# A change to a kernel

A Trainium2 kernel in raw Bass. Each change is traced through the code before it is run; then its result is given, and at the end why.

## The inputs

From the reference program:

~~~python
kernel_name = 'mk_xattn_ffn_d4_seqx_r8_3d7530'
~~~

The reference program's inputs, by name, type and shape:

~~~text
x: float32 [64, 64, 128]
ctx_1024: float32 [64, 64, 128]
L0_xattn_Wq: float32 [128, 128]
L0_xattn_bq: float32 [128]
L0_xattn_Wk: float32 [128, 128]
L0_xattn_bk: float32 [128]
L0_xattn_Wv: float32 [128, 128]
L0_xattn_bv: float32 [128]
L0_xattn_Wo: float32 [128, 128]
L0_xattn_bo: float32 [128]
L0_ffn_router_w: float32 [8, 128]
L0_ffn_expert_w1: float32 [8, 512, 128]
L0_ffn_expert_b1: float32 [8, 512]
L0_ffn_expert_w2: float32 [8, 128, 512]
L0_ffn_expert_b2: float32 [8, 128]
L1_xattn_Wq: float32 [128, 128]
L1_xattn_bq: float32 [128]
L1_xattn_Wk: float32 [128, 128]
L1_xattn_bk: float32 [128]
L1_xattn_Wv: float32 [128, 128]
L1_xattn_bv: float32 [128]
L1_xattn_Wo: float32 [128, 128]
L1_xattn_bo: float32 [128]
L1_ffn_router_w: float32 [16, 128]
L1_ffn_router_b: float32 [16]
L1_ffn_w1: float32 [16, 128, 512]
L1_ffn_b1: float32 [16, 512]
L1_ffn_w2: float32 [16, 512, 128]
L1_ffn_b2: float32 [16, 128]
L2_xattn_igate_w: float32 [8, 384]
L2_xattn_igate_b: float32 [8]
L2_xattn_fgate_w: float32 [8, 384]
L2_xattn_fgate_b: float32 [8]
L2_xattn_out_w: float32 [128]
L2_ffn_Wr: float32 [8, 128]
L2_ffn_W1: float32 [8, 128, 512]
L2_ffn_b1: float32 [8, 512]
L2_ffn_W2: float32 [8, 512, 128]
L2_ffn_b2: float32 [8, 128]
L2_ffn_fw1: float32 [128, 512]
L2_ffn_fb1: float32 [512]
L2_ffn_fw2: float32 [512, 128]
L2_ffn_fb2: float32 [128]
L3_xattn_Wq: float32 [128, 128]
L3_xattn_bq: float32 [128]
L3_xattn_Wk: float32 [128, 128]
L3_xattn_bk: float32 [128]
L3_xattn_Wv: float32 [128, 128]
L3_xattn_bv: float32 [128]
L3_xattn_Wo: float32 [128, 128]
L3_xattn_bo: float32 [128]
L3_ffn_w1: float32 [512, 128]
L3_ffn_conv_w: float32 [512, 1, 3]
L3_ffn_conv_b: float32 [512]
L3_ffn_w2: float32 [128, 512]
~~~

## The kernel

This version passes the check below. Parts that the changes do not touch are left out, as marked.

~~~python
import numpy as np
from contextlib import ExitStack
import concourse.bass as bass
from concourse import mybir
FP32 = mybir.dt.float32
BF16 = mybir.dt.bfloat16
F16 = mybir.dt.float16
I32 = mybir.dt.int32
U32 = mybir.dt.uint32
ALU = mybir.AluOpType
ACT = mybir.ActivationFunctionType
AX = mybir.AxisListType
B, S, C = 64, 64, 128
TOK = B * S
P = 128
TILES = TOK // P
GT = 4
GROUP = GT * P
NG = TILES // GT
PAIRS = GT
LN_EPS = 1e-5
FF = 512
FK = FF // P
# ... lines 24 to 26 left out
        self.engine, self.sem, self.n = engine, sem, 0
# ... lines 28 to 35 left out
class Kit:
    def __init__(self, nc, A, ctx):
# ... lines 38 to 43 left out
        self.normed = nc.dram_tensor("normed_rows", (TOK, C), FP32, kind="Internal").ap()
# ... lines 45 to 47 left out
        self.ident = sb("identity", [P, P])
# ... lines 49 to 57 left out
def scoped(nc, stack, tag):
    sb = lambda name, shape, dt=FP32: stack.enter_context(nc.sbuf_tensor(f"{tag}_{name}", shape, dt))
    ps = lambda name, shape, dt=FP32: stack.enter_context(nc.psum_tensor(f"{tag}_{name}", shape, dt))
# ... lines 61 to 66 left out
    def sem(name):
        taken.append(nc.alloc_semaphore(name=f"{tag}_{name}"))
        return taken[-1]
# ... lines 70 to 83 left out
class Inputs:
    def __init__(self, kit, sem):
        self.kit, self.ident_in, self.loaded = kit, sem("ident_in"), sem("loaded")
        self.x_in = [sem(f"x_in{g}") for g in range(NG)]
    def load_x(self, sp, groups):
        x = self.kit.A["x"].rearrange("(t p) c -> p t c", p=P)
        for g in groups:
            sp.dma_start(self.kit.X[:, g * GT:(g + 1) * GT, :], x[:, g * GT:(g + 1) * GT, :]).then_inc(self.x_in[g], 16)
    def load_constants(self, sp):
        kit, A = self.kit, self.kit.A
# ... lines 94 to 98 left out
        kit, nc = self.kit, self.kit.nc
# ... lines 100 to 102 left out
class Fetched:
    RING = 2 * GT
    def __init__(self, kit, tag, sb, sem):
        self.kit, self.nc, self.rows_there = kit, kit.nc, MOES[tag].tiles * P
        self.rows = sb("rows", [P, self.RING, TOP_K, C])
        self.halved, self.added = sem("halved"), sem("added")
        self.here = [sem(f"here{i}") for i in range(self.RING)]
    def fetch(self, pool, f):
        slot = f % self.RING
        if f >= self.RING:
            pool.wait_ge(self.added, (f - self.RING) // 2 + 1)
# ... lines 114 to 117 left out
    def add(self, v, pair):
        X = self.kit.X
        for k in range(TOP_K):
            for f in (2 * pair, 2 * pair + 1):
                slot = f % self.RING
                if k == 0:
                    v.wait_ge(self.here[slot], 16 * TOP_K * (f // self.RING + 1))
                ins = self.nc.vector.scalar_tensor_tensor(X[:, f, :], self.rows[:, slot, k, :], self.kit.gate[:, k, f:f + 1], X[:, f, :], ALU.mult, ALU.add)
            if k == 0:
                ins.then_inc(self.halved, 1)
                v.wait_ge(self.halved, pair + 1)
        ins.then_inc(self.added, 1)
def mha(kit, tag, experts=None, ahead=None, ternary=None):
    nc, A = kit.nc, kit.A
    H, DH = 16, C // 16
# ... lines 133 to 139 stand in the diff
        W = {n: sb(n, [C, C]) for n in ("Wq", "Wk", "Wv", "Wo")}
        bias = {n: sb(n, [C, 1]) for n in ("bq", "bk", "bv")}
        bo = sb("bo", [P, C])
        cT = [sb(f"cT{i}", [C, GROUP]) for i in range(2)]
        stats, mv, var, rstd, shift = sb("stats", [P, GT, 6]), sb("mv", [P, GT, 2]), sb("var", [P, GT]), sb("rstd", [P, GT]), sb("shift", [P, GT])
        xn, xnT = sb("xn", [P, GT, C]), sb("xnT", [C, GROUP])
        QT, KT = [sb(f"QT{i}", [C, GROUP]) for i in range(2)], [sb(f"KT{i}", [C, GROUP]) for i in range(2)]
        Km, V2 = [sb(f"Km{i}", [C, NB, HH, S]) for i in range(2)], sb("V2", [P, V_RING * NB, HP, VW])
        D, PT = [sb(f"D{i}", [P, H * S]) for i in range(2)], sb("PT", [P, H * S])
        mx, rs = sb("mx", [P, 2, H]), sb("rs", [P, 2, HP, 2])
        O, OT = [sb(f"O{i}", [P, HP, 2, DH]) for i in range(2)], sb("OT", [C, P])
        ysb = [sb(f"ysb{i}", [P, C]) for i in range(2)]
# ... lines 152 to 158 stand in the diff
        s_ps, mx_ready, d_ready, t_ps, pT_ready, o_ps, rs_ready, o_ready, oT_ps, oT_ready, y_ps, y_out, y_added = (
            sem(n) for n in "s_ps mx_ready d_ready t_ps pT_ready o_ps rs_ready o_ready oT_ps oT_ready y_ps y_out y_added".split())
        X = kit.X
        results = Fetched(kit, experts, sb, sem) if experts else None
        inputs = None if experts else Inputs(kit, sem)
        weights = TernaryWeights(kit, *ternary, sb, sem) if ternary else None
        WEIGH_AT = GT
# ... lines 166 to 171 stand in the diff
            if inputs:
                inputs.load_x(sp, range(1))
            def context(g):
                s = g % 2
# ... lines 176 to 178 left out
            def keys(g):
                s = g % 2
                if g < 2:
                    sp.wait_ge(keys_blank[g], 1)
# ... lines 183 to 199 stand in the diff
                    inputs.load_constants(sp)
                if ahead and 2 <= g < 2 + PARTS:
                    load_experts(kit, sp, ahead, g - 2, PARTS)
            sp.wait_ge(rest_in, 16 * 6)
# ... lines 204 to 206 left out
        def _(pool):
            def roots(g):
                pool.wait_ge(var_ready, g + 1)
                if g >= 1:
                    pool.wait_ge(xn_ready, g)
                nc.gpsimd.tensor_tensor(rstd[:, :], var[:, :], kit.minus_half[:, :], ALU.pow).then_inc(rstd_ready, 1)
            def add_bias(g):
                pool.wait_ge(rest_in, 16 * 6)
                pool.wait_ge(xn_ready, g + 1)
                x = X[:, g * GT:(g + 1) * GT, :]
                nc.gpsimd.tensor_tensor(x, x, bo[:, :].unsqueeze(1).to_broadcast([P, GT, C]), ALU.add).then_inc(bo_added, 1)
            def add_y(j):
                pool.wait_ge(bo_added, j // GT + 1)
# ... lines 220 to 234 stand in the diff
                    add_y(n - 3)
                if inputs and n == 2 * GT:
                    inputs.lay_out(pool)
                if weights and 0 <= n - WEIGH_AT < weights.SPLIT:
                    weights.split_bias(pool, n - WEIGH_AT)
        @block.scalar
        def _(act):
            def copy_y(j):
# ... lines 243 to 245 left out
                nc.scalar.activation(ysb[j % 2][:, :], p_y[:, P:P + C], ACT.Copy).then_inc(y_out, 1)
            def exponential(j, h):
# ... lines 248 to 250 left out
                nc.scalar.activation(PT[:, h * 512:(h + 1) * 512], p_t[:, :], ACT.Exp, scale=SCALE).then_inc(pT_ready, 1)
            def turned(j):
                act.wait_ge(oT_ps, j + 1)
                if j >= 1:
                    act.wait_ge(y_ps, j)
                nc.scalar.activation(OT[:, :], p_y[:, 0:P], ACT.Identity, bias=bias["bv"][:, :]).then_inc(oT_ready, 1)
# ... lines 257 to 263 stand in the diff
                    act.wait_ge(v_blank, 3)
                act.wait_ge(v_ps, g + 1)
                if g >= V_RING:
                    act.wait_ge(o_ps, GT * (g - V_RING) + GT)
                slots = V2[:, g % V_RING * NB:(g % V_RING + 1) * NB].rearrange("p (t e) i c -> p t e i c", e=2)
                for e in range(2):
                    for a in range(2):
# ... lines 271 to 293 stand in the diff
                act.dma_start(W[n][:, :], A[f"{tag}_{n}"]).then_inc(rest_in, 16)
            for n in ("bq", "bv"):
                act.dma_start(bias[n][:, :], A[f"{tag}_{n}"].rearrange("(c a) -> c a", a=1)).then_inc(rest_in, 16)
            act.dma_start(bo[:, :], A[f"{tag}_bo"].rearrange("(a c) -> a c", a=1).to_broadcast([P, C])).then_inc(rest_in, 16)
            if weights:
                weights.load(act)
            act.wait_ge(k_in, 16 * 2)
# ... lines 301 to 323 stand in the diff
            by_head = lambda j: p_s[j % 2][:, :].rearrange("p (h k) -> p h k", k=S)
            def largest(j):
                v.wait_ge(s_ps, j + 1)
                nc.vector.tensor_reduce(mx[:, j % 2, :], by_head(j), AX.X, ALU.max).then_inc(mx_ready, 1)
            def subtract(j):
# ... lines 329 to 331 left out
                nc.vector.tensor_tensor(D[j % 2][:, :].rearrange("p (h k) -> p h k", k=S), by_head(j),
                                        mx[:, j % 2, :].unsqueeze(2).to_broadcast([P, H, S]), ALU.subtract).then_inc(d_ready, 1)
            def inverse_sums(j):
                v.wait_ge(o_ps, j + 1)
                nc.vector.reciprocal(rs[:, j % 2, :, :], po[:, :, 2 * DH:VW]).then_inc(rs_ready, 1)
            def weighted(j):
# ... lines 338 to 340 left out
                nc.vector.tensor_tensor(O[j % 2][:, :, :, :], po[:, :, 0:2 * DH].rearrange("p i (a c) -> p i a c", c=DH),
                                        rs[:, j % 2, :, :].unsqueeze(3).to_broadcast([P, HP, 2, DH]), ALU.mult).then_inc(o_ready, 1)
            def statistics(g):
                if inputs:
                    v.wait_ge(inputs.x_in[g], 16)
                else:
                    v.wait_ge(results.added, 2 * g + 2)
# ... lines 348 to 351 left out
                if g >= 1:
                    v.wait_ge(shift_ready, g)
# ... lines 354 to 360 left out
            def shifts(g):
                v.wait_ge(rstd_ready, g + 1)
                if g >= 1:
                    v.wait_ge(xn_ready, g)
                nc.vector.scalar_tensor_tensor(shift[:, :], mv[:, :, 0], -1.0, rstd[:, :], ALU.mult, ALU.mult).then_inc(shift_ready, 1)
            def blank_keys(i):
                nc.vector.memset(Km[i][:, :, :, :], 0.0).then_inc(keys_blank[i], 1)
            if inputs:
                nc.vector.memset(kit.minus_half[:, :], -0.5)
            else:
                blank_keys(0)
            nc.vector.memset(V2[:, :, :, :], 0.0).then_inc(v_blank, 1)
            v.wait_ge(v_blank, 1)
# ... lines 374 to 381 stand in the diff
                    inverse_sums(n - 1)
                if weights and n == WEIGH_AT + weights.SUMMED:
                    weights.mean(v, p_o)
                if tile(n + 1):
# ... lines 386 to 400 stand in the diff
        def _(pe):
# ... lines 402 to 408 stand in the diff
                for b in range(2):
                    for r in range(2):
                        half = slice(r * S, (r + 1) * S)
                        ins = nc.tensor.matmul(p_s[j % 2][b * S:(b + 1) * S, r * 512:(r + 1) * 512], QT[g % 2][half, t * P + b * S:t * P + (b + 1) * S],
                                               Km[g % 2][half, t * 2 + b], start=True, stop=True)
                ins.then_inc(s_ps, 1)
            def weigh(j):
                g, t = j // GT, j % GT
                if t == 0:
                    pe.wait_ge(v_ready, g + 1)
                if j >= 1:
                    pe.wait_ge(o_ready, j)
                if weights and j + 1 == WEIGH_AT + weights.SUMMED:
                    weights.total(pe, p_o)
                for h in range(2):
                    pe.wait_ge(pT_ready, 2 * j + h + 1)
                    for i in range(4 * h, 4 * h + 4):
                        for b in range(2):
                            ins = nc.tensor.matmul(p_o[b * S:(b + 1) * S, i * VW:(i + 1) * VW], PT[:, i * P + b * S:i * P + (b + 1) * S],
                                                   V2[:, g % V_RING * NB + t * 2 + b, i, :], start=True, stop=True)
                ins.then_inc(o_ps, 1)
            def output(j):
                pe.wait_ge(oT_ready, j + 1)
                nc.tensor.matmul(p_y[:, P:P + C], OT[:, :], W["Wo"][:, :], start=True, stop=True).then_inc(y_ps, 1)
            def turn(j, h):
# ... lines 434 to 436 left out
                for i in range(4):
                    ins = nc.tensor.transpose(p_t[:, i * P:(i + 1) * P], D[j % 2][:, (4 * h + i) * P:(4 * h + i + 1) * P], kit.ident[:, :])
                ins.then_inc(t_ps, 1)
            def turn_back(j):
                pe.wait_ge(o_ready, j + 1)
                if j >= 1:
                    pe.wait_ge(y_out, j)
# ... lines 444 to 450 stand in the diff
                if g == 0:
                    pe.wait_ge(rest_in, 16 * 6)
                pe.wait_ge(kT_ready, g + 1)
                for t in range(GT):
                    ins = nc.tensor.matmul(p_j[:, t * C:(t + 1) * C], cT[g % 2][:, t * P:(t + 1) * P], W["Wv"][:, :], start=True, stop=True)
                ins.then_inc(v_ps, 1)
# ... lines 457 to 470 stand in the diff
                    scores(n + 1)
                if tile(n - 1):
# ... lines 473 to 490 stand in the diff
    def __init__(self, routed, cap, fallback, gates):
        self.routed, self.cap, self.fallback, self.gates = routed, cap, fallback, gates
        self.experts = routed + fallback
        most = TOK * TOP_K // P + self.experts - 1
# ... lines 495 to 504 left out
        kit.W1, kit.W2 = sb("w1", [C, E, FF]), sb("w2", [P, E, FK, C])
        kit.B1, kit.B2 = sb("b1", [P, E, FK]), sb("b2", [P, E, C])
        mix()
        moe(kit, tag)
def load_experts(kit, engine, tag, part=0, parts=1):
    A, E = kit.A, MOES[tag].experts
    some = slice(part * E // parts, (part + 1) * E // parts)
# ... lines 512 to 518 left out
def moe(kit, tag):
    nc = kit.nc
    with ExitStack() as st:
# ... lines 522 to 525 left out
        r.kept, r.weight, r.spread, r.spill = sb("kept", [P, 2, TILES]), sb("weight", [P, 2, TILES]), sb("spread", [P, TILES, MOES[tag].routed]), sb("spill", [P, TILES])
# ... lines 527 to 539 left out
def router(kit, tag, r):
    nc, A, m = kit.nc, kit.A, MOES[tag]
    E = m.routed
    with ExitStack() as st:
        sb, ps, sem = scoped(nc, st, tag + "_r")
# ... lines 545 to 549 left out
        xn, xnT = sb("xn", [P, TILES, C]), [sb(f"xnT{i}", [C, GROUP]) for i in range(2)]
        top_i = sb("top_i", [P, TILES, 8], U32)
        p_x, p_l = [ps(f"p_x{i}", [P, GROUP]) for i in range(2)], [ps(f"p_l{i}", [P, 512]) for i in range(2)]
        weights, halves_set, dve, var_ready, rstd_ready, shift_ready = (
            sem(n) for n in "weights halves_set dve var_ready rstd_ready shift_ready".split())
        xn_ready, xT_ps, xnT_ready, logits_ps, lg_read, topped, kept = (
            sem(n) for n in "xn_ready xT_ps xnT_ready logits_ps lg_read topped kept".split())
# ... lines 557 to 561 left out
        part = lambda q: slice(q * PART, (q + 1) * PART)
        @block.sync
        def _(sp):
            sp.dma_start(wr[:, :], A[f"{tag}_router_w"]).then_inc(weights, 16)
            sp.dma_start(br[:, :], A[f"{tag}_router_b"].rearrange("(a c) -> a c", a=1).to_broadcast([P, E])).then_inc(weights, 16)
            for g in range(NG):
                sp.wait_ge(xn_ready, g + 1)
                sp.dma_start(kit.normed[g * GROUP:(g + 1) * GROUP, :].rearrange("(t p) c -> p t c", p=P), xn[:, g * GT:(g + 1) * GT, :]).then_inc(kept, 16)
            sp.wait_ge(kept, 16 * NG)
# ... lines 571 to 578 left out
        def _(pe):
            pe.wait_ge(weights, N_WEIGHTS)
            for g in range(NG + 1):
                if g < NG:
                    pe.wait_ge(xn_ready, g + 1)
                    if g >= 2:
                        pe.wait_ge(xnT_ready, g - 1)
                    for j in range(GT):
                        ins = nc.tensor.transpose(p_x[g % 2][:, j * P:(j + 1) * P], xn[:, g * GT + j, :], kit.ident[:, :])
                    ins.then_inc(xT_ps, 1)
                if g >= 1:
                    t = (g - 1) % 2
                    pe.wait_ge(xnT_ready, g)
                    if g >= 3:
                        pe.wait_ge(lg_read, g - 2)
                    for j in range(GT):
                        ins = nc.tensor.matmul(p_l[t][:, j * E:(j + 1) * E], xnT[t][:, j * P:(j + 1) * P], wr[:, :], start=True, stop=True)
                    ins.then_inc(logits_ps, 1)
        @block.scalar
        def _(act):
            for g in range(NG + 1):
                if g < NG:
                    act.wait_ge(shift_ready, g * GT // PART + 1)
                    for t in range(g * GT, (g + 1) * GT):
                        ins = nc.scalar.activation(xn[:, t, :], X[:, t, :], ACT.Identity, bias=shift[:, t:t + 1], scale=rstd[:, t:t + 1])
                    ins.then_inc(xn_ready, 1)
                if g >= 1:
                    t = (g - 1) % 2
                    act.wait_ge(xT_ps, g)
                    if g >= 3:
                        act.wait_ge(logits_ps, g - 2)
                    nc.scalar.activation(xnT[t][:, :], p_x[t][:, :], ACT.Copy).then_inc(xnT_ready, 1)
        @block.vector
        def _(v):
            def center(q):
                v.wait_ge(rstd_ready, q + 1)
                nc.vector.scalar_tensor_tensor(shift[:, part(q)], mv[:, part(q), 0], -1.0, rstd[:, part(q)], ALU.mult, ALU.mult).then_inc(shift_ready, 1)
# ... lines 616 to 634 left out
            for g in range(NG):
                tiles = slice(g * GT, (g + 1) * GT)
# ... lines 637 to 645 left out
            index(NG - 1).then_inc(topped, 1)
            v.wait_ge(topped, 2 * NG)
            nc.vector.tensor_copy(r.chosen[:, :, :], top_i[:, :, 0:TOP_K]).then_inc(topped, 1)
            v.wait_ge(topped, 2 * NG + 1)
def plan(kit, tag, r):
    nc, m = kit.nc, MOES[tag]
    E, R, T = m.experts, m.routed, TILES
    with ExitStack() as st:
        sb, ps, sem = scoped(nc, st, tag + "_p")
# ... lines 655 to 658 left out
        ex, pr, kp, open_ = r.spread, r.weight, r.kept, r.open
        sl, over = sb("sl", [P, 2, T]), sb("over", [P, T])
        at = [pos, tot]
# ... lines 662 to 667 left out
        dve, counted, exps, asked = sem("dve"), sem("counted"), sem("exps"), sem("asked")
# ... lines 669 to 676 left out
        def _(pe):
            for n in range(ROUNDS):
                pe.wait_ge(asked, n + 1)
# ... lines 680 to 684 left out
        def _(v):
# ... lines 686 to 706 left out
            if not m.fallback:
                tt(both[:, :, :], M[0][:, :, :], M[1][:, :, :], ALU.add).then_inc(asked, 1)
# ... lines 709 to 717 left out
            else:
                c.step(tt(row[:, 0:R, :], M[0][:, 0:R, :], M[1][:, 0:R, :], ALU.add))
                for e in range(E):
                    if e < R:
                        tt(both[:, e, :], row[:, e, :], open_[:, :], ALU.mult).then_inc(asked, 1)
                    else:
                        ts(both[:, e, :], open_[:, :], -1.0, 1.0, ALU.mult, ALU.add).then_inc(asked, 1)
# ... lines 725 to 747 left out
            for k in range(TOP_K):
                c.done(nc.vector.tensor_reduce(kp[:, k, :], M[k][:, :, :].rearrange("p e t -> p t e"), AX.X, ALU.add))
                c.done(tt(at[k][:, :, :], M[k][:, :, :], row[:, :, :], ALU.mult))
            c.sync()
            for k in range(TOP_K):
                c.done(nc.vector.tensor_reduce(sl[:, k, :], at[k][:, :, :].rearrange("p e t -> p t e"), AX.X, ALU.add))
# ... lines 754 to 767 left out
def gates(kit, tag, r, v, done):
# ... lines 769 to 771 left out
    ex, pr, kp, open_, es, den = r.spread, r.weight, r.kept, r.open, r.sum, r.den
# ... lines 773 to 798 left out
def list_tokens(kit, tag, r):
    nc, T = kit.nc, MOES[tag].tiles
    Q = GT * TOP_K
    with ExitStack() as st:
        sb, ps, sem = scoped(nc, st, tag + "_l")
# ... lines 804 to 809 left out
        def _(v):
            for n in range(NG):
# ... lines 812 to 821 left out
            v.wait_ge(summed, NG)
# ... lines 823 to 825 left out
        def _(pe):
            for n in range(NG):
                pe.wait_ge(rows_ready, n + 1)
                pe.wait_ge(tokens_ready, n + 1)
                for q in range(Q):
                    ins = nc.tensor.matmul(p_rows[:, 0:T], at_row[n % 2][:, :, q], token_at[n % 2][:, :, q],
                                           start=(n == 0 and q == 0), stop=(n == NG - 1 and q == Q - 1))
                ins.then_inc(summed, 1)
def run_experts(kit, tag, r):
    nc, m = kit.nc, MOES[tag]
    T, D = m.tiles, 4
    with ExitStack() as st:
        sb, ps, sem = scoped(nc, st, tag + "_e")
# ... lines 839 to 848 left out
        def experts_of(engine, first, n):
            inside = [i for i in range(first, first + n) if 0 <= i < T] if isinstance(first, int) else None
            tiles = r.tile_expert[0:1, bass.ds(first, n)] if inside is None else r.tile_expert[0:1, inside[0]:inside[-1] + 1]
            _, found = nc.values_load_multi_w_load_instructions(
                tiles, engines=[engine.engine], min_val=0, max_val=m.experts - 1,
                skip_runtime_bounds_check_because="a count of experts held to at most the last one when it is made")
# ... lines 855 to 889 left out
        def _(act):
            act.wait_ge(*experts)
            def step(n, s, expert, u, live, after):
                if live(n + 3):
                    if after(n + 3, D):
                        act.wait_ge(h_ps, n)
                    nc.scalar.activation(w1[(s + 3) % D][:, :], kit.W1[:, bass.ds(expert[u], 1), :].squeeze(1), ACT.Copy).then_inc(w1_ready, 1)
# ... lines 897 to 924 left out
        def _(pe):
            pe.wait_ge(*experts)
            def step(n, s, expert, u, live, after):
# ... lines 928 to 935 left out
                if live(n + 2):
# ... lines 937 to 939 left out
                    nc.tensor.transpose(p_x[s % 2][:, 0:P], xin[:, (s + 2) % D, :], kit.ident[:, :]).then_inc(x_ps, 1)
# ... lines 941 to 949 left out
class Results:
    def __init__(self, kit, tag, sb, sem):
        self.kit, self.nc, self.rows_there = kit, kit.nc, MOES[tag].tiles * P
        self.rows, self.where = ([sb(f"{n}{i}", shape, dt) for i in range(2)] for n, shape, dt in (
            ("rows", [P, GT, TOP_K, C], FP32), ("where", [P, GT, TOP_K], I32)))
        self.staged, self.halved, self.added = sem("staged"), sem("halved"), sem("added")
# ... lines 956 to 958 left out
    def add(self, v, g, s, live):
        nc, X = self.nc, self.kit.X
        for k in range(TOP_K):
            for j in range(GT):
                if k == 0:
                    v.wait_ge(self.here[s][j], 16 * (g - s) + 32)
                t = bass.ds(g * GT + j, 1)
                x = X[:, t, :].squeeze(1)
                ins = nc.vector.scalar_tensor_tensor(x, self.rows[s][:, j, k, :], self.kit.gate[:, k, t], x, ALU.mult, ALU.add)
            if k == 0:
                ins.then_inc(self.halved, 1)
                v.wait_ge(self.halved, g + 1)
        ins.then_inc(self.added, 1)
        v.wait_ge(self.added, g + 1)
        if live(g + 2):
            self.stage(g + 2, s)
        self.kit.passed(v)
    def fetch(self, pool, g, s, after):
        pool.wait_ge(self.staged, g + 1)
        if after(g, 2):
            pool.wait_ge(self.added, g - 1)
# ... lines 980 to 985 left out
def attention(kit, tag, experts, ahead):
    nc, A = kit.nc, kit.A
    SCALE = C ** -0.5
    NB = GROUP // S
    with ExitStack() as st:
        sb, ps, sem = scoped(nc, st, tag)
        w = {n: sb(n, [C, C]) for n in ("Wq", "Wk", "Wv", "Wo")}
        bias = {n: sb(n, [C, 1]) for n in ("bq", "bk", "bv")}
# ... lines 994 to 996 left out
        xn = [sb(f"xn{i}", [P, GT, C]) for i in range(2)]
        xnT = sb("xnT", [C, TOK])
        QT, KT, V = ([sb(f"{n}{i}", shape) for i in range(2)] for n, shape in (("QT", [C, GROUP]), ("KT", [C, GROUP]), ("V", [S, NB * C])))
# ... lines 1000 to 1003 left out
        kv_in, rest_in, dve, var_ready, std_ready, rstd_ready = (sem(n) for n in ("kv_in", "rest_in", "dve", "var_ready", "std_ready", "rstd_ready"))
# ... lines 1005 to 1010 left out
        results = Results(kit, experts, sb, sem)
# ... lines 1012 to 1016 left out
        def _(sp):
            for n in ("Wk", "Wv"):
                sp.dma_start(w[n][:, :], A[f"{tag}_{n}"]).then_inc(kv_in, 16)
            for n in ("Wq", "Wo"):
                sp.dma_start(w[n][:, :], A[f"{tag}_{n}"]).then_inc(rest_in, 16)
            for n in bias:
                sp.dma_start(bias[n][:, :], A[f"{tag}_{n}"].rearrange("(c a) -> c a", a=1)).then_inc(rest_in, 16)
            sp.wait_ge(bo_cleared, 1)
            sp.dma_start(bo[0:1, :], A[f"{tag}_bo"].rearrange("(a c) -> a c", a=1)).then_inc(rest_in, 16)
# ... lines 1026 to 1040 left out
        def _(act):
            act.wait_ge(rest_in, 96)
            LOADS = (0, 1, 4, 5, 6, 7)
            def step(n, s, live, after):
# ... lines 1045 to 1055 left out
                if live(n):
# ... lines 1057 to 1059 left out
                    nc.scalar.activation(V[s][:, :], p_v[0:S, :], ACT.Copy).then_inc(v_ready, 1)
                if live(n + 1):
                    act.wait_ge(xT_ps, n + 2)
                    nc.scalar.activation(xnT[:, group(n + 1)], p_x[:, :], ACT.Copy).then_inc(xnT_ready, 1)
                if live(n - 1):
                    act.wait_ge(t_ps, n)
                    nc.scalar.activation(PT[:, :], p_st[0:S, :], ACT.Copy).then_inc(pT_ready, 1)
                if live(n + 1):
                    act.wait_ge(q_ps, n + 2)
                    if after(n + 1, 2):
                        act.wait_ge(s_ps, n)
                    nc.scalar.activation(QT[t][:, :], p_q[:, :], ACT.Identity, bias=bias["bq"][:, :]).then_inc(qT_ready, 1)
            run(act, step)
        @block.vector
        def _(v):
# ... lines 1075 to 1079 left out
            v.wait_ge(rest_in, 96)
            tt, ts = nc.vector.tensor_tensor, nc.vector.tensor_scalar
            def step(n, s, live, after):
# ... lines 1083 to 1104 left out
                if live(n):
# ... lines 1106 to 1108 left out
                    ts(KT[s][:, :], p_k[:, :], bias["bk"][:, :], None, ALU.add).then_inc(kT_ready, 1)
# ... lines 1110 to 1116 left out
                if live(n - 2):
# ... lines 1118 to 1120 left out
                    nc.vector.scalar_tensor_tensor(aT[:, :], p_a[:, :], bias["bv"][:, :], xnT[:, group(m)], ALU.add, ALU.add).then_inc(a_ready, 1)
                if live(n + 2):
# ... lines 1123 to 1125 left out
                    if after(n + 2, 2):
                        v.wait_ge(xT_ps, n + 1)
                    for j in range(GT):
                        ins = ts(xn[s][:, j, :], x(j), mv[:, j, 0:1], rstd[:, j:j + 1], ALU.subtract, ALU.mult)
                    ins.then_inc(xn_ready, 1)
# ... lines 1131 to 1137 left out
        def _(pe):
            pe.sem_inc(y_ps, 1)
            pe.wait_ge(rest_in, 96)
            pe.wait_ge(kv_in, 32)
            def step(n, s, live, after):
                t = 1 - s
                if live(n - 1):
                    pe.wait_ge(qT_ready, n)
                    pe.wait_ge(kT_ready, n)
# ... lines 1147 to 1154 left out
                if live(n):
                    pe.wait_ge(ctx_in[s], 8 * (n - s) + 16)
                    if after(n, 1):
                        pe.wait_ge(kT_ready, n)
                    nc.tensor.matmul(p_k[:, :], w["Wk"][:, :], cT[s][:, :], start=True, stop=True).then_inc(k_ps, 1)
                    if after(n, 1):
                        pe.wait_ge(v_ready, n)
# ... lines 1162 to 1165 left out
                if live(n - 2):
                    m = n - 2
                    pe.wait_ge(v_ready, m + 1)
# ... lines 1169 to 1174 left out
                if live(n + 1):
                    pe.wait_ge(xn_ready, n + 2)
                    if after(n + 1, 1):
                        pe.wait_ge(xnT_ready, n + 1)
                    for j in range(GT):
                        ins = nc.tensor.transpose(p_x[:, j * P:(j + 1) * P], xn[t][:, j, :], kit.ident[:, :])
                    ins.then_inc(xT_ps, 1)
# ... lines 1182 to 1197 left out
                if live(n + 1):
                    pe.wait_ge(xnT_ready, n + 2)
                    if after(n + 1, 1):
                        pe.wait_ge(qT_ready, n + 1)
                    nc.tensor.matmul(p_q[:, :], w["Wq"][:, :], xnT[:, group(n + 1)], start=True, stop=True).then_inc(q_ps, 1)
            run(pe, step)
def mlstm(kit, tag, experts, ahead):
    nc, A = kit.nc, kit.A
    H, DH = 8, 16
    HH, HP = H // 2, H // 2
    VW = 2 * DH + 2
    NB = GROUP // S
    EPS = 1e-6
    FAR = 1e30
    HALVES, CHUNKS = 2, 8
    CHUNK = 2 * P
    ROWS = H * CHUNKS
# ... lines 1215 to 1217 left out
    with ExitStack() as st:
        sb, ps, sem = scoped(nc, st, tag)
# ... lines 1220 to 1225 left out
        QT, V2 = sb("QT", [C, TOK]), sb("V2", [P, B, HP, VW])
# ... lines 1227 to 1230 left out
        xn = [sb(f"xn{i}", [P, GT, C]) for i in range(2)]
        fg, ig, soft, cs, minus_g, minus_m = (sb(n, [P, CHUNK]) for n in "fg ig soft cs minus_g minus_m".split())
        low = soft
        Km, right = [sb(f"Km{i}", [C, NB, HH, S]) for i in range(2)], [sb(f"right{i}", [P, NB, HH, S]) for i in range(2)]
# ... lines 1235 to 1239 left out
        p_x, p_g, p_t, p_o = (ps(n, [P, 512]) for n in ("p_x", "p_g", "p_t", "p_o"))
# ... lines 1241 to 1245 left out
        keys_in, right_in = [sem(f"keys_in{i}") for i in range(2)], [sem(f"right_in{i}") for i in range(2)]
        stored = sem("stored")
        dve, var_ready, std_ready, shift_ready, xn_ready, xT_ps, qT_ready, v_made, g_ps, kv_done = (
            sem(n) for n in "dve var_ready std_ready shift_ready xn_ready xT_ps qT_ready v_made g_ps kv_done".split())
        fi_ready, abs_ready, exp_ready, log_ready, chained, low_ready, low_ps, en_exp, en_ready = (
            sem(n) for n in "fi_ready abs_ready exp_ready log_ready chained low_ready low_ps en_exp en_ready".split())
        d_ps, s_ps, e_ready, c_ready, t_ps, cT_ready, o_ps, sums_ready, normed, cen_ready, sq_ready, hv_ready, root_ready, hr_ready, scaled, halves_set, last_scaled, y_added = (
            sem(n) for n in "d_ps s_ps e_ready c_ready t_ps cT_ready o_ps sums_ready normed cen_ready sq_ready hv_ready root_ready hr_ready scaled halves_set last_scaled y_added".split())
        X = kit.X
        results = Fetched(kit, experts, sb, sem)
# ... lines 1256 to 1261 left out
        def _(sp):
# ... lines 1263 to 1277 left out
            def keys(g):
# ... lines 1279 to 1281 left out
                for i in range(H):
                    q = slice(i * DH, (i + 1) * DH)
                    sp.dma_start(Km[s][q, :, i % HH, :], A["ctxT"][q, g * GROUP:(g + 1) * GROUP].rearrange("c (b t) -> c b t", t=S)).then_inc(keys_in[s], 16)
            def forgets(g):
# ... lines 1286 to 1289 left out
                for r in range(2):
                    sp.dma_start(right[s][r * S:r * S + HH, :, :, :].rearrange("p b h t -> p (b h t)"),
                                 spread_g[f, r * HH:(r + 1) * HH, j:j + GT].rearrange("h j b i t -> h (j b i t)")).then_inc(right_in[s], 16)
                    sp.dma_start(left[s][r * S + HH:r * S + H, :], rows_m[f, r * HH:(r + 1) * HH, j * P:(j + GT) * P]).then_inc(right_in[s], 16)
            def store(f):
# ... lines 1295 to 1297 left out
                for h in range(H):
                    at = f * ROWS + h * CHUNKS
                    sp.dma_start(spread_g[f, h, :, :, h % HH, :].rearrange("(c u) b t -> c (u b) t", u=2),
                                 minus_g[at:at + CHUNKS, :].rearrange("c (q t) -> c q t", t=S)).then_inc(stored, 16)
                sp.wait_ge(chained, CHAIN * f + 4)
                sp.dma_start(rows_m[f].rearrange("h (c x) -> (h c) x", x=CHUNK), minus_m[rows(f), :]).then_inc(stored, 16)
                sp.wait_ge(stored, 16 * (H + 1) * (f + 1))
            for g in range(2):
                context(g)
            for f in range(HALVES):
                sp.dma_start(spread_g[f].rearrange("h j b i t -> (h j b) (i t)"), A["zeros"].to_broadcast([H * CHUNKS * 4, HH * S])).then_inc(blank, 16)
# ... lines 1309 to 1343 left out
        def _(act):
# ... lines 1345 to 1399 left out
            def turned(j):
# ... lines 1401 to 1430 left out
        def _(v):
# ... lines 1432 to 1509 left out
            def normalise(k):
                f = k // CHUNKS
                at = 0
                def own(ins):
# ... lines 1514 to 1529 left out
            def spread(k):
# ... lines 1531 to 1576 left out
        def _(pe):
# ... lines 1578 to 1612 left out
            def scores(j):
# ... lines 1614 to 1619 left out
                at = lambda p, b, r: p[b * S:(b + 1) * S, r * 512:r * 512 + HH * S]
                half = lambda r: slice(r * S, (r + 1) * S)
# ... lines 1622 to 1672 left out
        self.kit, self.tag, self.q = kit, tag, q
# ... lines 1674 to 1754 left out
        mha(kit, attn, experts, ternary=(ffn, q))
        quantised_ffn(kit, ffn, q, out)
def quantised_ffn(kit, tag, q, out):
    nc, A = kit.nc, kit.A
    TAPS, ROUND = q.TAPS, q.ROUND
    with ExitStack() as st:
        sb, ps, sem = scoped(nc, st, tag + "_m")
        stats, mv, var = sb("stats", [P, GT, 6]), sb("mv", [P, GT, 2]), sb("var", [P, GT])
        rstd, shift = [sb(f"rstd{i}", [P, GT]) for i in range(2)], [sb(f"shift{i}", [P, GT]) for i in range(2)]
        xn, xq = ([sb(f"{n}{i}", [P, GT, C]) for i in range(2)] for n in ("xn", "xq"))
# ... lines 1765 to 1773 left out
        p_t = [ps(f"p_t{i}", [P, 2 * FF], BF16) for i in range(2)]
        p_y = [ps(f"p_y{i}", [P, 512]) for i in range(2)]
        set_up, dve, max_ready, stored = (sem(n) for n in "set_up dve max_ready stored".split())
        sums, var_ready, rstd_ready, shift_ready, xn_ready, scale_ready, rounded, xq_ready, xT_ps, xT_ready = (
            sem(n) for n in "sums var_ready rstd_ready shift_ready xn_ready scale_ready rounded xq_ready xT_ps xT_ready".split())
        h_ps, s_ready, scaled, hq_ready, hT_ps, hT_ready, y_ps, y_added = (
# ... lines 1780 to 1784 left out
        def group_at(n, lead):
            return (n + lead) // GT if (n + lead) % GT == 0 and 0 <= n + lead < TILES else None
# ... lines 1787 to 1804 left out
        def _(v):
            tt, ts, stt = nc.vector.tensor_tensor, nc.vector.tensor_scalar, nc.vector.scalar_tensor_tensor
            DVE_STEPS = 2
            def spread(g):
# ... lines 1809 to 1851 left out
            def add(j):
                v.wait_ge(y_ps, j + 1)
                v.wait_ge(scaled, j + 1)
                x = X[:, j, :]
                stt(x, p_y[j % 2][:, 0:C], y_scale[:, j:j + 1], x, ALU.mult, ALU.add).then_inc(y_added, 1)
# ... lines 1857 to 1871 left out
        def _(act):
# ... lines 1873 to 1887 left out
            def turned(g):
# ... lines 1889 to 1963 left out
        kit = Kit(nc, A, ctx)
# ... lines 1965 to 1970 left out
def arrays_for(inputs):
# ... lines 1972 to 1989 left out
    bias = lambda b: np.ascontiguousarray(b.reshape(-1, FK, P).transpose(2, 0, 1))
# ... lines 1991 to 2034 left out
~~~

## The check

Each version is built for the chip and then run in the instruction-level simulator with its race detector on. The run must end, and the outputs must be finite and agree with the reference within bounds. A version can fail by a data race, a semaphore race, a deadlock, NaN or inf, wrong values, a read of memory that it has not written, or a refusal by the build. The simulator fills memory that was never written with NaN and refuses most reads of bytes that still belong to an earlier tile.

## Change 1, to the kernel above

~~~diff
--- before.py
+++ after.py
@@ -133,7 +133,7 @@
     HH, HP, VW = H // 2, H // 2, 2 * DH + 2
     NB, V_RING, PARTS = GROUP // S, 3, 4
     SCALE = DH ** -0.5
-    FETCH = 11
+    FETCH = 13
     FIRST, LAST = -FETCH, TILES + 3
     with ExitStack() as st:
         sb, ps, sem = scoped(nc, st, tag)
@@ -152,7 +152,7 @@
         p_s = [ps(f"p_s{i}", [P, H * S]) for i in range(2)]
         p_j, p_t, p_o, p_y = (ps(n, [P, 512]) for n in ("p_j", "p_t", "p_o", "p_y"))
         k_in, rest_in, v_blank = sem("k_in"), sem("rest_in"), sem("v_blank")
-        keys_blank = [sem(f"keys_blank{i}") for i in range(2)]
+        keys_blank, first_keys_in = [sem(f"keys_blank{i}") for i in range(2)], sem("first_keys_in")
         ctx_in, keys_in = [sem(f"ctx_in{i}") for i in range(2)], [sem(f"keys_in{i}") for i in range(2)]
         dve, var_ready, rstd_ready, shift_ready, xn_ready, xT_ps, xnT_ready, q_ps, qT_ready, k_ps, kT_ready, v_ps, v_ready, bo_added = (
             sem(n) for n in "dve var_ready rstd_ready shift_ready xn_ready xT_ps xnT_ready q_ps qT_ready k_ps kT_ready v_ps v_ready bo_added".split())
@@ -166,6 +166,19 @@
         block = st.enter_context(nc.Block())
         tile = lambda j: 0 <= j < TILES
         group_at = lambda n, lead: (n + lead) // GT if (n + lead) % GT == 0 and 0 <= (n + lead) // GT < NG else None
+        def rows_at(g):
+            at = GT * g
+            if g == 0:
+                return dict(added=(-10, -9), spread=-8, rooted=-7, centred=-6, scaled=(-5, -5), turned=-4, asked=-3)
+            if results and g == 1:
+                return dict(added=(-1, 0), spread=0, rooted=0, centred=1, scaled=(1, 1), turned=2, asked=2)
+            if results and g == 2:
+                return dict(added=(1, 2), spread=2, rooted=3, centred=4, scaled=(4, 4), turned=at - 3, asked=at - 2)
+            return dict(added=(at - 10, at - 9), spread=at - 8, rooted=at - 7, centred=at - 6, scaled=(at - 6, at - 5), turned=at - 3, asked=at - 2)
+        due = lambda n, what: [g for g in range(NG) if rows_at(g)[what] == n]
+        due_half = lambda n, what, i: [g for g in range(NG) if rows_at(g)[what][i] == n]
+        BY_POOL = 5 if inputs else 0
+        keys_there = lambda g: 16 * (H * (g // 2 + 1) - (0 if g % 2 else BY_POOL))
         @block.sync
         def _(sp):
             column = lambda n: A[f"{tag}_{n}"].rearrange("(c a) -> c a", a=1)
@@ -183,17 +196,21 @@
                 sp.wait_ge(kT_ready, g + 1)
                 if g >= 2:
                     sp.wait_ge(s_ps, GT * (g - 2) + GT)
-                for h in range(H):
+                for h in range(BY_POOL if g == 0 else 0, H):
                     own = slice(h * DH, (h + 1) * DH)
                     sp.dma_start(Km[s][own, :, h % HH, :], KT[s][own, :].rearrange("c (b s) -> c b s", s=S)).then_inc(keys_in[s], 16)
             context(0)
             sp.dma_start(W["Wk"][:, :], A[f"{tag}_Wk"]).then_inc(k_in, 16)
             sp.dma_start(bias["bk"][:, :], column("bk")).then_inc(k_in, 16)
+            if inputs:
+                inputs.load_x(sp, range(1, 2))
             context(1)
+            if inputs:
+                inputs.load_x(sp, range(2, 3))
             for g in range(NG):
                 keys(g)
                 if inputs and g == 0:
-                    inputs.load_x(sp, range(1, NG))
+                    inputs.load_x(sp, range(3, NG))
                 if g + 2 < NG:
                     context(g + 2)
                 if inputs and g == 1:
@@ -220,15 +237,20 @@
                 pool.wait_ge(y_out, j + 1)
                 nc.gpsimd.tensor_tensor(X[:, j, :], X[:, j, :], ysb[j % 2][:, :], ALU.add).then_inc(y_added, 1)
             if inputs:
-                for i in range(2):
-                    nc.gpsimd.memset(Km[i][:, :, :, :], 0.0).then_inc(keys_blank[i], 1)
+                nc.gpsimd.memset(Km[0][:, :, :, :], 0.0).then_inc(keys_blank[0], 1)
             for n in range(FIRST, LAST):
                 if results and tile(n + FETCH):
                     results.fetch(pool, n + FETCH)
-                if n + FETCH == GT:
-                    roots(0)
-                if (g := group_at(n, 5)):
+                if inputs and n == 1 - GT:
+                    nc.gpsimd.memset(Km[1][:, :, :, :], 0.0).then_inc(keys_blank[1], 1)
+                for g in due(n, "rooted"):
                     roots(g)
+                if inputs and n == -GT:
+                    pool.wait_ge(kT_ready, 1)
+                    pool.wait_ge(keys_blank[0], 1)
+                    for h in range(BY_POOL):
+                        own = slice(h * DH, (h + 1) * DH)
+                        pool.dma_start(Km[0][own, :, h % HH, :], KT[0][own, :].rearrange("c (b s) -> c b s", s=S)).then_inc(first_keys_in, 16)
                 if (g := group_at(n, 3)) is not None:
                     add_bias(g)
                 if tile(n - 3):
@@ -257,7 +279,7 @@
             def keys(g):
                 act.wait_ge(k_ps, g + 1)
                 if g >= 2:
-                    act.wait_ge(keys_in[g % 2], 16 * H * (g // 2))
+                    act.wait_ge(keys_in[g % 2], keys_there(g - 2))
                 nc.scalar.activation(KT[g % 2][:, :], p_j[:, :], ACT.Identity, bias=bias["bk"][:, :]).then_inc(kT_ready, 1)
             def values(g):
                 if g == 0:
@@ -271,23 +293,25 @@
                         ins = nc.scalar.activation(slots[a * S:(a + 1) * S, :, e, :, a * DH:(a + 1) * DH],
                                                    p_j[e * S:(e + 1) * S, :].rearrange("p (t i c) -> p t i c", t=GT, c=2 * DH)[:, :, :, a * DH:(a + 1) * DH], ACT.Copy)
                 ins.then_inc(v_ready, 1)
-            def normalised(g):
-                act.wait_ge(shift_ready, g + 1)
-                if g >= 1:
-                    act.wait_ge(xT_ps, g)
-                for j in range(GT):
+            def normalised(g, half):
+                if half == 0:
+                    act.wait_ge(shift_ready, g + 1)
+                    if g >= 1:
+                        act.wait_ge(xT_ps, g)
+                for j in range(half * GT // 2, (half + 1) * GT // 2):
                     ins = nc.scalar.activation(xn[:, j, :], X[:, g * GT + j, :], ACT.Identity, bias=shift[:, j:j + 1], scale=rstd[:, j:j + 1])
-                ins.then_inc(xn_ready, 1)
+                if half == 1:
+                    ins.then_inc(xn_ready, 1)
             def rows_turned(g):
                 act.wait_ge(xT_ps, g + 1)
                 if g >= 1:
                     act.wait_ge(q_ps, g)
-                nc.scalar.activation(xnT[:, :], p_j[:, :], ACT.Copy).then_inc(xnT_ready, 1)
+                nc.scalar.activation(xnT[:, :], (p_j if g else p_t)[:, :], ACT.Copy).then_inc(xnT_ready, 1)
             def queries(g):
                 act.wait_ge(q_ps, g + 1)
                 if g >= 2:
                     act.wait_ge(s_ps, GT * (g - 2) + GT)
-                nc.scalar.activation(QT[g % 2][:, :], p_j[:, :], ACT.Identity, bias=bias["bq"][:, :]).then_inc(qT_ready, 1)
+                nc.scalar.activation(QT[g % 2][:, :], (p_j if g else p_o)[:, :], ACT.Identity, bias=bias["bq"][:, :]).then_inc(qT_ready, 1)
             if inputs:
                 act.dma_start(kit.ident[:, :], A["ident"]).then_inc(inputs.ident_in, 16)
             for n in ("Wv", "Wq", "Wo"):
@@ -301,23 +325,29 @@
             for n in range(FIRST, LAST):
                 if tile(n - 3):
                     copy_y(n - 3)
+                for g in due(n, "turned"):
+                    if rows_at(g)["asked"] == n:
+                        rows_turned(g)
                 if tile(n):
                     exponential(n, 0)
+                for g in due(n, "asked"):
+                    if g == 0:
+                        act.wait_ge(rest_in, 16 * 6)
+                    queries(g)
                 if tile(n - 2):
                     turned(n - 2)
                 if (g := group_at(n, 5)) is not None:
                     keys(g)
-                if (g := group_at(n, 3)) is not None:
-                    rows_turned(g)
-                if (g := group_at(n, 2)) is not None:
-                    if g == 0:
-                        act.wait_ge(rest_in, 16 * 6)
-                    queries(g)
+                for g in due(n, "turned"):
+                    if rows_at(g)["asked"] != n:
+                        rows_turned(g)
                 if tile(n):
                     exponential(n, 1)
                 if (g := group_at(n, 4)) is not None:
                     values(g)
-                    normalised(g)
+                for half in range(2):
+                    for g in due_half(n, "scaled", half):
+                        normalised(g, half)
         @block.vector
         def _(v):
             po = p_o[:, 0:HP * VW].rearrange("p (i c) -> p i c", c=VW)
@@ -374,8 +404,6 @@
             nc.vector.memset(V2[0:S, :, :, 2 * DH:2 * DH + 1], 1.0).then_inc(v_blank, 1)
             nc.vector.memset(V2[S:P, :, :, 2 * DH + 1:VW], 1.0).then_inc(v_blank, 1)
             for n in range(FIRST, LAST):
-                if (g := group_at(n, 4)) is not None:
-                    shifts(g)
                 if tile(n + 1):
                     largest(n + 1)
                 if tile(n - 1):
@@ -386,15 +414,16 @@
                     subtract(n + 1)
                 if tile(n - 1):
                     weighted(n - 1)
+                for g in due(n, "centred"):
+                    shifts(g)
                 if results:
-                    if (g := group_at(n, 8)) is not None:
-                        results.add(v, 2 * g)
-                    if (g := group_at(n, 7)) is not None:
-                        results.add(v, 2 * g + 1)
-                if (g := group_at(n, 6)) is not None:
+                    if n == -1 - GT:
+                        blank_keys(1)
+                    for half in range(2):
+                        for g in due_half(n, "added", half):
+                            results.add(v, 2 * g + half)
+                for g in due(n, "spread"):
                     statistics(g)
-                if results and n == 1 - GT:
-                    blank_keys(1)
                 if weights and 0 <= n - WEIGH_AT < weights.STEPS:
                     weights.ternarise(v, n - WEIGH_AT)
         @block.tensor
@@ -402,7 +431,9 @@
             def scores(j):
                 g, t = j // GT, j % GT
                 if t == 0:
-                    pe.wait_ge(keys_in[g % 2], 16 * H * (g // 2 + 1))
+                    if BY_POOL and g == 0:
+                        pe.wait_ge(first_keys_in, 16 * BY_POOL)
+                    pe.wait_ge(keys_in[g % 2], keys_there(g))
                     pe.wait_ge(qT_ready, g + 1)
                 if j >= 2:
                     pe.wait_ge(d_ready, j - 1)
@@ -444,7 +475,9 @@
                 nc.tensor.transpose(p_y[:, 0:P], O[j % 2][:, :, :, :].rearrange("p i a c -> p (i a c)"), kit.ident[:, :]).then_inc(oT_ps, 1)
             def keys(g):
                 pe.wait_ge(ctx_in[g % 2], 16 * (g // 2 + 1))
-                if g >= 1:
+                if g == 1:
+                    pe.wait_ge(v_ready, 1)
+                if g >= 2:
                     pe.wait_ge(qT_ready, g)
                 nc.tensor.matmul(p_j[:, :], W["Wk"][:, :], cT[g % 2][:, :], start=True, stop=True).then_inc(k_ps, 1)
             def values(g):
@@ -457,14 +490,15 @@
             def turn_rows(g):
                 if g == 0 and inputs:
                     pe.wait_ge(inputs.ident_in, 16)
-                pe.wait_ge(v_ready, g + 1)
+                if g >= 1:
+                    pe.wait_ge(v_ready, g + 1)
                 pe.wait_ge(xn_ready, g + 1)
                 for j in range(GT):
-                    ins = nc.tensor.transpose(p_j[:, j * P:(j + 1) * P], xn[:, j, :], kit.ident[:, :])
+                    ins = nc.tensor.transpose((p_j if g else p_t)[:, j * P:(j + 1) * P], xn[:, j, :], kit.ident[:, :])
                 ins.then_inc(xT_ps, 1)
             def queries(g):
                 pe.wait_ge(xnT_ready, g + 1)
-                nc.tensor.matmul(p_j[:, :], W["Wq"][:, :], xnT[:, :], start=True, stop=True).then_inc(q_ps, 1)
+                nc.tensor.matmul((p_j if g else p_o)[:, :], W["Wq"][:, :], xnT[:, :], start=True, stop=True).then_inc(q_ps, 1)
             pe.wait_ge(k_in, 16 * 2)
             for n in range(FIRST, LAST):
                 if tile(n + 1):
@@ -473,18 +507,22 @@
                     weigh(n - 1)
                 if tile(n - 3):
                     output(n - 3)
+                for g in due(n, "turned"):
+                    if rows_at(g)["asked"] == n:
+                        turn_rows(g)
                 if tile(n):
                     turn(n, 0)
+                for g in due(n, "asked"):
+                    queries(g)
                 if tile(n - 2):
                     turn_back(n - 2)
                 if (g := group_at(n, 5)) is not None:
                     keys(g)
                 if (g := group_at(n, 4)) is not None:
                     values(g)
-                if (g := group_at(n, 3)) is not None:
-                    turn_rows(g)
-                if (g := group_at(n, 2)) is not None:
-                    queries(g)
+                for g in due(n, "turned"):
+                    if rows_at(g)["asked"] != n:
+                        turn_rows(g)
                 if tile(n):
                     turn(n, 1)
 class Moe:
~~~

### Trace

1. The diff, hunk by hunk.
 - `FETCH` 11 to 13, so `FIRST` = -13 and `LAST` = 35.
 - New semaphore `first_keys_in`.
 - New tables `rows_at`, `due`, `due_half`, `BY_POOL`, `keys_there`.
 - Sync: `keys(0)` sends heads 5..15 when `inputs`; x groups 1 and 2 are loaded earlier.
 - Pool: the `Km[1]` memset moves to n = -3; `roots` follows the table; five head DMAs go into `Km[0]` at n = -4.
 - ACT: KT wait through `keys_there`; `normalised` is split in halves; group 0 rows are read from `p_t` and group 0 queries from `p_o`; order follows the table.
 - DVE: `shifts`, `results.add` and `statistics` follow the table; `blank_keys(1)` moves to n = -5.
 - PE: scores wait on two key semaphores; `keys(1)` waits on `v_ready`; group 0 turns into `p_t` and queries into `p_o`; order follows the table.

2. Split keys, `inputs` case. H = 16, BY_POOL = 5. `keys_in[0]` receives 11 × 16 = 176 for group 0, and `keys_there(0)` = 16 × (16 - 5) = 176. Group 2 adds 256, total 432, and `keys_there(2)` = 16 × 27 = 432. Odd groups: `keys_there(1)` = 256. The counts agree. Pool waits `kT_ready` 1 and `keys_blank[0]` 1 before writing heads 0..4, so the memset has landed and KT[0] is written.

3. May ACT overwrite KT[0] in `keys(2)` while a Pool DMA still reads it? ACT waits only `keys_in[0]` ≥ 176, not `first_keys_in`. It also waits `k_ps` 3. PE issues that matmul at n = 3, after `scores(0)` at n = -1, which sits behind `pe.wait_ge(first_keys_in, 16 * BY_POOL)`, that is 80. The chain covers the read.

4. `Km[1]`: memset by Pool at n = -3, increment `keys_blank[1]`. Sync `keys(1)` has `sp.wait_ge(keys_blank[g], 1)`. In the results case DVE blanks at n = -5, before anything on DVE waits for group 1. This closes.

5. Bank `p_t` for group 0. PE writes it at n = -4, ACT reads it and increments `xnT_ready`, and PE `queries(0)` waits `xnT_ready` 1 before `turn(0, 0)` at n = 0 rewrites it. Bank `p_o`: PE writes at n = -3, ACT reads and increments `qT_ready`; `scores(0)` at n = -1 waits `qT_ready` 1 before `weigh(0)` at n = 1. Both banks are handed over in order.

6. Bank `p_j`. `keys(0)` at -5, `values(0)` at -4 behind `kT_ready` 1, `keys(1)` at -1 behind `v_ready` 1, `values(1)` at 0, `turn_rows(1)` behind `v_ready` 2, `queries(1)` at 2, `keys(2)` at 3 behind `qT_ready` 2. Nobody shares the bank unordered. At n = -4 ACT does `rows_turned(0)` before `values(0)`; does PE block on `v_ready` first? No: `if g >= 1` guards that wait, so PE reaches the transposes.

7. Halved normalisation. `xn_ready` rises only after half 1. `shifts(g)` and `roots(g)` wait `xn_ready` ≥ g, so `rstd` and `shift` survive both halves. The general entry gives scaled = (at - 6, at - 5), with half 0 of g always before half 1 of g.

8. Same check for `inputs` statistics: group 1 spread at -4, rooted -3, centred -2, scaled (-2, -1). Group 0 centred at -6 and scaled at -5 come before. `roots(1)` waits `var_ready` 2 from n = -4. No cycle here.

9. Results case, "added" table: g = 0 (-10, -9); g = 1 (-1, 0); g = 2 (1, 2); g = 3: at = 12, so (2, 3); g = 4 (6, 7); g = 5 (10, 11). Pairs are 2g + half. At n = 2 two entries fall together: g = 2 in half 1 and g = 3 in half 0. In which order does DVE take them?

10. The loop is `for half in range(2):` outside `for g in due_half(n, "added", half):`. At n = 2, half = 0 finds g = 3 and calls `results.add(v, 6)`. Only then does half = 1 find g = 2 and call `results.add(v, 5)`. Pair 6 precedes pair 5.

11. Does `Fetched.add` depend on the order? Each call does `ins.then_inc(self.halved, 1)` and then `v.wait_ge(self.halved, pair + 1)`. Calls before n = 2: pairs 0, 1 (n = -10, -9), 2 (-1), 3 (0), 4 (1). So `halved` = 5. The call for pair 6 raises it to 6 and waits for 7. The other increment would come from pair 5, later on the same DVE stream. No printed line elsewhere increments `halved`.

12. Does pair 6 reach that wait at all? It first needs `here` for f = 12 and 13, slots 4 and 5, at 16 × 2 × 2 = 64. Pool fetches them at n = -1 and n = 0, behind `added` ≥ (12 - 8)//2 + 1 = 3, met by pair 2 at n = -1. Earlier DVE work at n = 1: `shifts(1)` needs `rstd_ready` 2, from Pool `roots(1)` at n = 0, which needs `var_ready` 2 from DVE at n = 0 after pairs 2 and 3. Group 1's turn and queries share n = 2: PE turns the rows before `turn(2, 0)` and ACT copies them before `exponential(2, 0)`, so no cycle occurs earlier. The DVE gets to the wait and stays there.

13. Is the results case used? `mha(kit, attn, experts, ternary=(ffn, q))` passes `experts`, and the table's own branches serve it; the caller that supplies the value is left out. The first `mha` with `inputs` shows no fault, so execution gets that far.

14. Weighing. Buffers and banks moved for group 0 close on `xnT_ready`, `qT_ready` and `first_keys_in`. The swapped pairs 6 and 5 leave `halved` at 6 under a wait for 7, on every schedule. Once DVE stops, PE and ACT follow for want of `d_ready` and `rs_ready`. The forecast is a hang in the `mha` that takes expert results.

Verdict before the run: it deadlocks (chance of passing: 3 in 100).

### Result

The version deadlocked.

~~~text
DeadlockException: Deadlock detected!
simulate(): machine quiescent with 16 timeline(s) still parked — deadlock:
  core 0 I-15479: parked on SemWait { wait: SyncWait { sync_type: semaphore, id: 123, ant_name: Some("L3_xattn_v_ps"), wait_mode: sem_ge_imm, wait_value: Some(3), wait_reg: None }, receive_overhead_ns: 0 }
  core 0 I-15707: parked on SemWait { wait: SyncWait { sync_type: semaphore, id: 113, ant_name: Some("L3_xattn_var_ready"), wait_mode: sem_ge_imm, wait_value: Some(3), wait_reg: None }, receive_overhead_ns: 8 }
  core 0 I-16039: parked on SemWait { wait: SyncWait { sync_type: semaphore, id: 136, ant_name: Some("L3_xattn_y_ps"), wait_mode: sem_ge_imm, wait_value: Some(2), wait_reg: None }, receive_overhead_ns: 8 }
  core 0 I-16587: parked on SemWait { wait: SyncWait { sync_type: semaphore, id: 139, ant_name: Some("L3_xattn_halved"), wait_mode: sem_ge_imm, wait_value: Some(7), wait_reg: None }, receive_overhead_ns: 7 }
[cut]
~~~

## Trying a fix

Steps 10 and 11 found it: the printed `L3_xattn_halved` wait for 7 is pair 6's, and DVE reaches pair 5 only later. The message is cut after four waits. The repair can visit groups before halves; the `scaled` table has no such overlap.

~~~diff
--- before.py
+++ after.py
@@ -420,7 +420,8 @@
                     if n == -1 - GT:
                         blank_keys(1)
-                    for half in range(2):
-                        for g in due_half(n, "added", half):
-                            results.add(v, 2 * g + half)
+                    for g in range(NG):
+                        for half in range(2):
+                            if rows_at(g)["added"][half] == n:
+                                results.add(v, 2 * g + half)
                 for g in due(n, "spread"):
                     statistics(g)
~~~

Group-first order makes DVE take pair 5 and then pair 6 at n = 2, so `halved` reaches 6 and then 7, and `added` counts whole pairs in order. The table keeps its timing, and no tile or semaphore is added. Fetches of f = 12 and 13 need only `added` 3. The remaining risk is a race or ordering fault beyond n = 2 of this block that the hang hid; the printed waits for groups 2 and 3 close. Chance of passing: 88 in 100.

The patched version passed the check.

The run confirms that taking groups before halves ends the hang and that no race or wrong value lay behind it in the simulator; the patched version was not run on a chip. The patch cures the fault: it swaps two adds on one in-order stream, adds no wait and gives up no part of the change. The split `scaled` loop needs no mending, since no two groups share a trip there.

## Why change 1 failed

The rule comes from the code of `Fetched.add`: `halved` counts calls, while the wait uses the pair's number, so calls must go in pair order. Before the change the fixed leads of 8 and 7 put the two pairs of each group on trips of their own, in ascending order. A chip would hang too (not run), because the increment stands behind its own wait in one in-order queue.

The trace in hindsight. The forecast was right, and by the real cause; steps 9 to 11 decided it. One side remark is false: step 14 says PE and ACT stop for want of `d_ready` and `rs_ready`. `subtract(3)` at n = 2 runs before the adds, so `scores(5)` gets its `d_ready`. At n = 4 PE stops in `weigh(3)` at `pe.wait_ge(o_ready, j)`, a wait for 3, because `weighted(2)` belongs to n = 3 on the Vector engine. ACT then lacks `y_ps` 2, as the message prints. The forecast does not rest on this.

The result settles step 13, which rested on the left-out caller: `L3_xattn` runs with expert results. It also bears out step 12, that the stream gets as far as pair 6. That step took `TOP_K` as 2, whose definition is not printed. No second fault was named, and the pass of the patched version showed none.

To carry over. When a schedule table replaces fixed calls, list the trips on which two entries of one kind fall due, and check that the loop issues them in the order their semaphore counts assume. Here each wait used the pair's number while the semaphore counted calls.
